# GNN attention layer: leaky ReLU split between ScalarE and a PSUM accumulation, left-row add moved to VectorE, step loop reordered on three engines

A Trainium2 kernel in raw Bass, reviewed for correctness before it was run.

## The reference

~~~python
import numpy as np
import jax
import jax.numpy as jnp
def _softmax(x, axis=-1):
    return jax.nn.softmax(x, axis=axis)
def _gelu(x):
    return jax.nn.gelu(x, approximate=True)
def _silu(x):
    return jax.nn.silu(x)
def _sigmoid(x):
    return jax.nn.sigmoid(x)
def _layernorm(x, axis=-1, eps=1e-05):
    m = jnp.mean(x, axis=axis, keepdims=True)
    v = jnp.var(x, axis=axis, keepdims=True)
    return (x - m) / jnp.sqrt(v + eps)
def _scatter_add(tgt, idx, src, axis=0):
    return tgt.at[idx].add(src)
def _segment_sum(src, seg, n):
    return jax.ops.segment_sum(src, seg, n)
kernel_name = 'mk_gnn_resnorm_d1_gnn_r8_120e50'
def setup_inputs(seed: int=0):
    np.random.seed(seed)
    _w = jnp.asarray
    def _rec_inputs():
        import jax
        import jax.numpy as jnp
        _gk = jax.random.key(seed)
        x = -0.000202 + 1 * jax.random.normal(jax.random.fold_in(_gk, 1), (6250, 128), jnp.float32)
        src = jax.random.randint(jax.random.fold_in(_gk, 2), (100000,), 0, 6250, jnp.int32)
        dst = jnp.minimum((6250 * jax.random.uniform(jax.random.fold_in(_gk, 3), (100000,)) ** 2.0).astype(jnp.int32), 49999)
        _o = jnp.argsort(dst, stable=True)
        src = src[_o]
        dst = dst[_o]
        edge_attr_128 = -8.16379e-05 + 0.999858 * jax.random.normal(jax.random.fold_in(_gk, 12), (100000, 128), jnp.float32)
        return (x, src, dst, edge_attr_128)
    x, src, dst, edge_attr_128 = _rec_inputs()
    def _L0_gnn_setup():
        import jax, jax.numpy as jnp
        import numpy as np
        N, E, D = (6250, 100000, 128)
        SLOPE = 0.2
        key = jax.random.key(seed)
        ks = jax.random.split(key, 8)
        x = jax.random.normal(ks[0], (N, D), dtype=jnp.float32)
        alpha = jax.random.normal(ks[1], (E, D), dtype=jnp.float32)
        Wl = jax.random.normal(ks[2], (D, D), dtype=jnp.float32) / np.sqrt(D).astype(np.float32)
        bl = jax.random.normal(ks[3], (D,), dtype=jnp.float32) * 0.01
        Wr = jax.random.normal(ks[4], (D, D), dtype=jnp.float32) / np.sqrt(D).astype(np.float32)
        br = jax.random.normal(ks[5], (D,), dtype=jnp.float32) * 0.01
        src = jax.random.randint(ks[6], (E,), 0, N, dtype=jnp.int64)
        dst = jax.random.randint(ks[7], (E,), 0, N, dtype=jnp.int64)
        return {'x': x, 'alpha': alpha, 'Wl': Wl, 'bl': bl, 'Wr': Wr, 'br': br, 'src': src, 'dst': dst}
    _L0_gnn_all = _L0_gnn_setup()
    _L0_gnn_in = {k: v for k, v in _L0_gnn_all.items() if k in ('Wl', 'bl', 'Wr', 'br')}
    del _L0_gnn_all
    return {'x': x, 'src': src, 'dst': dst, 'edge_attr_128': edge_attr_128, 'L0_gnn_Wl': _L0_gnn_in['Wl'], 'L0_gnn_bl': _L0_gnn_in['bl'], 'L0_gnn_Wr': _L0_gnn_in['Wr'], 'L0_gnn_br': _L0_gnn_in['br']}
def reference(x, src, dst, edge_attr_128, L0_gnn_Wl, L0_gnn_bl, L0_gnn_Wr, L0_gnn_br):
    import jax
    import jax.numpy as jnp
    def _L0_gnn_ref(x, alpha, Wl, bl, Wr, br, src, dst):
        import jax, jax.numpy as jnp
        import numpy as np
        N, E, D = (6250, 100000, 128)
        SLOPE = 0.2
        n_nodes = x.shape[0]
        hl = x @ Wl.T + bl
        hr = x @ Wr.T + br
        s = (jnp.take(hl, src, axis=0) + jnp.take(hr, dst, axis=0)) * alpha
        s = jnp.where(s >= 0, s, SLOPE * s)
        smax = jax.ops.segment_max(s, dst, num_segments=n_nodes)
        e = jnp.exp(s - jnp.take(smax, dst, axis=0))
        denom = jax.ops.segment_sum(e, dst, num_segments=n_nodes)
        att = e / jnp.take(denom, dst, axis=0)
        msg = jnp.take(x, src, axis=0) * att
        return jax.ops.segment_sum(msg, dst, num_segments=n_nodes)
    x = _layernorm(x + _L0_gnn_ref(x, edge_attr_128, L0_gnn_Wl, L0_gnn_bl, L0_gnn_Wr, L0_gnn_br, src, dst), axis=-1)
    return x
_drawn_inputs = setup_inputs
def setup_inputs(seed=0):
    import zlib
    import numpy as np
    out = dict(_drawn_inputs(seed))
    spreads = {}
    factors = {'L0_gnn_bl': 8.0, 'L0_gnn_br': 8.0}
    for name, (base, spread) in spreads.items():
        noise = np.random.default_rng([zlib.crc32(name.encode()), seed]).standard_normal(out[name].shape)
        drawn = base * np.exp(spread * noise) if base else spread * noise
        out[name] = jnp.asarray(drawn.astype(out[name].dtype))
    for name, factor in factors.items():
        out[name] = (out[name] * factor).astype(out[name].dtype)
    return out
~~~

## The kernel before

This version passed the check below.

Parts that the change does not touch are left out, as marked.

~~~python
def build_gnn_layer(nc, x, src, dst, edge_attr, w_left, b_left, w_right, b_right, out):
    from contextlib import ExitStack
    import concourse.bass as bass
    from concourse import mybir
    f32, i32, bf16 = mybir.dt.float32, mybir.dt.int32, mybir.dt.bfloat16
    ALU = mybir.AluOpType
    ACT = mybir.ActivationFunctionType
    EngineType = mybir.EngineType
    P = 128
    N, D = x.shape
    E = src.shape[0]
    BLOCKS = -(-N // P)
    ROWS_LAST = N - (BLOCKS - 1) * P
    WIDE = 4
    CHUNKS = -(-E // (8 * P)) * 8
    SHORT = CHUNKS * P - E
    CR, SR = CHUNKS // 8, SHORT // 8
    SPLIT = SHORT * (P - 1)
    PAIRS = CHUNKS + BLOCKS - 1
    STEPS = PAIRS // WIDE
    PR = PAIRS // 8
    GE = WIDE * P
    ROW = 2 * D
    SLOTS = 8
    ATTRS = 5
    LINES = 5
    EDGES = 8
    FIRST = 6
    LEAD = 5
    FRONT = 16
    BIG = 1.0e38
    SLOPE = 0.2
    EPS = 1.0e-5
    TINY = 1.0e-15
    FAR = 16384.0
    CW = 2 * P + 1
    CH = 7
    QUAD = 4
    EARLY = 3
    SHARED = 8
    MOST = 4
    QUADS = -(-BLOCKS // QUAD)
    ACC = (BLOCKS + WIDE - 1) * P
    SPARE = ACC
    RECIP = [STEPS - 7, STEPS - 5, STEPS - 4, STEPS - 3, STEPS - 2, STEPS - 1, STEPS]
    READY = [(CH * (c + 1) + CHUNKS - 2) // WIDE for c in range(CH)]
# ... lines 47 to 49 left out
    rows_dram = nc.dram_tensor("gather_rows", [N, ROW], f32, kind="Internal").ap()
    chunk_dram = nc.dram_tensor("chunk_rows", [CHUNKS, CW], i32, kind="Internal").ap()
    line_dram = nc.dram_tensor("step_lines", [STEPS, 5 * GE], bf16, kind="Internal").ap()
    ctx = ExitStack()
    with ctx:
        def sb(name, shape, dt=f32):
            return ctx.enter_context(nc.sbuf_tensor(name, shape, dt))
        def pb(name, shape=(P, 512), dt=f32):
            return ctx.enter_context(nc.psum_tensor(name, list(shape), dt))
        def sem(name):
            return ctx.enter_context(nc.semaphore(name))
# ... lines 61 to 66 left out
        x_all, left_all = table[:, :, 0:D], table[:, :, D:ROW]
        attr = sb("attr", [P, ATTRS, WIDE, D])
        line = sb("line", [P, LINES, GE + 2], bf16)
        edge = sb("edge", [P, EDGES, GE], bf16)
        nodeT = sb("nodeT", [P, P], bf16)
        xg = sb("xg", [P, SLOTS, WIDE, ROW])
        srcT = sb("srcT", [P, PAIRS], i32)
        onehot = sb("onehot", [P, 3, WIDE, P])
        onehotT = sb("onehotT", [P, 2, WIDE * P], bf16)
        v = sb("v", [P, WIDE * D])
        s = sb("s", [P, 2, WIDE, D])
        B = sb("B", [P, 3, GE])
        z = sb("z", [P, 2, GE])
        gap = sb("gap", [P, 2])
        factor = sb("factor", [P, 2])
        had = sb("had", [P, 2, 1])
        ex = sb("ex", [P, 2, 2, WIDE, D])
        step_t = sb("step_t", [P, STEPS * 4], i32)
        step_pe = sb("step_pe", [33, STEPS + 4, 8], i32)
        ident = sb("ident", [P, P])
# ... lines 87 to 121 left out
        hits = xg_f[0:CR, 3072:3072 + PAIRS].bitcast(bf16).rearrange("p (a k) -> p a k", a=2)
        pair_i = attr_f[0:PR, 0:8 * CW].bitcast(i32).rearrange("p (t c) -> p t c", t=8)
        dst_f = flat(ex[:, 0, :, :, :])[0:PR, :].rearrange("p (t e) -> p t e", t=8)
        dst_rows = xg_f[0:CR, 6656:7680].bitcast(i32).rearrange("p (j e) -> p j e", j=8)
        prev_dst = dst_rows[:, :, 0]
        src_f = xg_f[0:PR, 2048:3072].rearrange("p (t e) -> p t e", t=8)
        lines = xg_f[0:PR, 5120:5120 + 5 * GE].bitcast(bf16).rearrange("p (s h e) -> p s h e", s=2, h=5)
        diff = onehot[0:PR, 0:2, :, :].rearrange("p a i n -> p (a i) n")
        rel2 = B[0:PR, 0:2, :].rearrange("p a e -> p (a e)").rearrange("p (t e) -> p t e", t=8)
        sq = s[0:PR, :, :, :].rearrange("p a i d -> p a (i d)")
        halves = lambda a: a.rearrange("p (s j) e -> p s (j e)", s=2)
        y = attr_f[:, 0:2 * CH * D].rearrange("p (c b d) -> p c b d", c=2, b=CH)
        ps_u = [pb("ps_u0"), pb("ps_u1")]
        ps_sT = pb("ps_sT")
        ps_q = pb("ps_q")
        ps_z = pb("ps_z")
        ps_w = pb("ps_w", (P, 2, 512))
        ps_F = pb("ps_F")
        ps_x = [ps_z, ps_F]
# ... lines 141 to 148 left out
        c_set = sem("c_set"); c_id = sem("c_id"); c_iota = sem("c_iota"); c_done = sem("c_done"); node_ok = sem("node_ok"); p_in = sem("p_in"); none_ok = sem("none_ok")
        w_in_s = sem("w_in_s"); b_in_s = sem("b_in_s"); x_in = [sem(f"x_in{i}") for i in range(CH)]
        chunks_out = sem("chunks_out"); hits_ok = sem("hits_ok");
        col_ps = sem("col_ps"); at_ok = sem("at_ok"); pair_in = sem("pair_in"); srcf_ok = sem("srcf_ok")
        rel_ok = sem("rel_ok"); sq_ok = sem("sq_ok"); high_ok = sem("high_ok"); t_ps = sem("t_ps"); src_sb = sem("src_sb"); lines_ok = sem("lines_ok")
        lines_out = sem("lines_out"); more_out = sem("more_out"); step_ok = sem("step_ok"); step_in = sem("step_in")
        right_ps = sem("right_ps"); r_ok = sem("r_ok"); rv_ok = sem("rv_ok"); zero_ok = sem("zero_ok"); edge_set = sem("edge_set"); wT_ps = sem("wT_ps"); wT_sb = sem("wT_sb")
        xT_ps = sem("xT_ps"); xT_sb = sem("xT_sb"); h_ps = sem("h_ps"); left_ok = sem("left_ok"); high_r = sem("high_r"); mid_ps = sem("mid_ps"); mid_r = sem("mid_r"); low_ps = sem("low_ps"); bias_ok = sem("bias_ok"); edge_ok = sem("edge_ok");
        rows_out = [sem(f"rows_out{i}") for i in range(QUADS)]; dv = sem("dv"); const_ok = sem("const_ok")
        spare_ok = sem("spare_ok")
        attr_in = [sem(f"attr_in{i}") for i in range(ATTRS)]
        line_in = [sem(f"line_in{i}") for i in range(LINES)]
        edge_in = [sem(f"edge_in{i}") for i in range(EDGES)]
        rows_in = [sem(f"rows_in{i}") for i in range(SLOTS)]
        q_ps = sem("q_ps"); qT_ps = sem("qT_ps"); oh_ok = sem("oh_ok"); ohT_ok = sem("ohT_ok")
        u_ps = sem("u_ps"); v_ok = sem("v_ok"); s_ok = sem("s_ok"); sT_ps = sem("sT_ps")
        F_ok = sem("F_ok"); B_ok = sem("B_ok"); z_ok = sem("z_ok"); gap_ok = sem("gap_ok"); fixed = sem("fixed"); had_ok = sem("had_ok")
        z_ps = sem("z_ps"); e_ok = sem("e_ok"); e2_ok = sem("e2_ok"); factor_ok = sem("factor_ok"); msg_ok = sem("msg_ok")
        sums_ps = sem("sums_ps"); kept = sem("kept"); rest_ok = sem("rest_ok")
        xf_in = [sem(f"xf_in{i}") for i in range(CH)]
        ratio_ok = sem("ratio_ok"); recip_ok = sem("recip_ok"); near_ok = sem("near_ok"); log_ok = sem("log_ok"); yv_ok = sem("yv_ok"); o_ps = sem("o_ps"); shift_ok = sem("shift_ok")
        stats_ok = sem("stats_ok"); rstd_ok = sem("rstd_ok"); y_ok = sem("y_ok"); var_ok = sem("var_ok"); logs_ok = sem("logs_ok")
        out_s = [sem("out_s0"), sem("out_s1")]
        xf = [xg[:, c, :, :].rearrange("p i d -> p (i d)")[:, 0:CH * D]
              .rearrange("p (b d) -> p b d", b=CH) for c in range(CH)]
        SURE = "the tables are counted on the chip from dst, whose values are nodes"
# ... lines 175 to 179 left out
        LAST = (SPARE, BLOCKS * P, P, BLOCKS * P)
        def has(k):
            return 0 <= k < STEPS
        block = ctx.enter_context(nc.Block())
        @block.sync
        def _(sp):
            sp.dma_start(w_in[:, 0, :], w_left).then_inc(w_in_s, 16)
            sp.dma_start(w_in[:, 1, :], w_right).then_inc(w_in_s, 16)
            for c in range(CH):
# ... lines 189 to 197 left out
                if c == 0:
                    for h, b_in in ((0, b_left), (1, b_right)):
                        sp.dma_start(bias[:, h, :], b_in.rearrange("(a n) -> a n", a=1).broadcast_to([P, D])).then_inc(b_in_s, 16)
                if c == 1:
                    sp.dma_start(chunk_dram[0:SHORT, 0:P], bass.AP(src.tensor, 0, [[P - 1, SHORT], [1, P]])).then_inc(chunks_out, 16)
                    sp.dma_start(chunk_dram[SHORT:CHUNKS, 0:P], src[SPLIT:E].rearrange("(c e) -> c e", e=P)).then_inc(chunks_out, 16)
                    sp.dma_start(chunk_dram[1:SHORT, P:CW], bass.AP(dst.tensor, P - 2, [[P - 1, SHORT - 1], [1, P + 1]]))\
# ... lines 205 to 223 left out
            sp.wait_ge(zero_ok, 1)
            sp.dma_start(step_pe[32:33, 0:STEPS, 0:4].rearrange("a (p s) c -> a p s c", s=2), step_i[:, 1, :, :]).then_inc(step_in, 16)
            sp.dma_start(step_pe[32:33, 4:STEPS + 4, 4:8].rearrange("a (p s) c -> a p s c", s=2), step_i[:, 2, :, :])\
                .then_inc(step_in, 16)
            sp.wait_ge(step_in, 64)
            def attr_of(k):
                first = regs(EngineType.SP, step_t[0:1, 4 * k:4 * k + 4], (E - P,) * 4)
                if k >= ATTRS:
                    sp.wait_ge(v_ok, k - ATTRS + 1)
                for i in range(WIDE):
                    sp.dma_start(attr[:, k % ATTRS, i, :], edge_attr[bass.ds(first[i], P), :])\
                        .then_inc(attr_in[k % ATTRS], 16)
            def edge_of(k):
                if k >= EDGES:
                    sp.wait_ge(q_ps, k - EDGES + 1)
                    sp.wait_ge(qT_ps, k - EDGES + 1)
                if k < FIRST:
                    sp.dma_start(edge[2:6, k, :], lines[k // 2:k // 2 + 1, k % 2, 1:5, :]).then_inc(edge_in[k], 16)
                else:
                    sp.dma_start(edge[2:6, k % EDGES, :], line_dram[k:k + 1, GE:5 * GE].rearrange("a (r e) -> (a r) e", r=4))\
                        .then_inc(edge_in[k % EDGES], 16)
            def line_of(k):
                if k >= LINES:
                    sp.wait_ge(B_ok, k - LINES + 1)
                sp.dma_start(line[:, k % LINES, 0:GE], line_dram[k:k + 1, 0:GE].broadcast_to([P, GE]))\
                    .then_inc(line_in[k % LINES], 16)
# ... lines 250 to 258 left out
            sp.dma_start(line_dram[2 * FRONT:STEPS].rearrange("(p s) c -> p (s c)", s=2),
                         lines[FRONT:PR].rearrange("p s h e -> p (s h e)")).then_inc(more_out, 16)
            attr_of(2)
            sp.wait_ge(lines_out, 16)
# ... lines 263 to 270 left out
            for c in range(CH):
                b0, b1 = c * CH, min((c + 1) * CH, BLOCKS - 1)
                sp.wait_ge(msg_ok, STEPS - SLOTS + 1 + c)
                if c == CH - 1:
                    sp.dma_start(xf[c][0:ROWS_LAST, CH - 1, :], x[(BLOCKS - 1) * P:N, :]).then_inc(xf_in[c], 16)
# ... lines 276 to 289 left out
        def _(pool):
            nc.gpsimd.memset(ident[:, :], 0.0).then_inc(c_id, 1)
            nc.gpsimd.iota(iota_i, [[1, 8], [8, PR]], base=0, channel_multiplier=0).then_inc(c_iota, 1)
            nc.gpsimd.iota(eight_i[:, :], [[1, 8]], base=0, channel_multiplier=8).then_inc(c_iota, 1)
# ... lines 294 to 304 left out
            G = nc.gpsimd
# ... lines 306 to 330 left out
            for k in range(STEPS):
# ... lines 332 to 338 left out
                if k >= SLOTS:
                    pool.wait_ge(msg_ok, k - SLOTS + 1)
                for i in range(WIDE):
                    pool.indirect_dma_start(
                        out=xg[:, k % SLOTS, i, :], out_offset=None, in_=rows_dram,
                        in_offset=bass.IndirectOffsetOnAxis(ap=srcT[:, k * WIDE + i:k * WIDE + i + 1], axis=0),
                    ).then_inc(rows_in[k % SLOTS], 16)
            for c in range(CH):
                cols = slice(c * CH * P, (c + 1) * CH * P)
                pool.wait_ge(recip_ok, c + 1)
                G.tensor_tensor(acc[:, 1, cols], acc[:, 1, cols], recip[:, cols], ALU.mult).then_inc(near_ok, 1)
                G.tensor_tensor(acc[:, 0, cols], acc[:, 0, cols], recip[:, cols], ALU.mult).then_inc(near_ok, 1)
        @block.tensor
        def _(pe):
# ... lines 353 to 355 left out
            for h in range(2):
                nc.tensor.transpose(ps_wT[:, h * D:(h + 1) * D], w_in[:, h, :], ident[:, :]).then_inc(wT_ps, 1)
            def flip(q):
                blocks = range(q * QUAD, min((q + 1) * QUAD, BLOCKS))
# ... lines 360 to 363 left out
                for b in blocks:
                    last = nc.tensor.transpose(ps_x[q % 2][:, (b % QUAD) * P:(b % QUAD + 1) * P],
                                               x_all[:, b, :], ident[:, :])
                last.then_inc(xT_ps, 1)
            def left(q):
                pe.wait_ge(xT_sb, q + 1)
# ... lines 370 to 372 left out
                for i in range(n):
                    last = nc.tensor.matmul(ps_left[q % 2][:, i * D:(i + 1) * D], xT_all[:, q * QUAD + i, :],
                                            wT[:, 0:D], start=(i == 0), stop=(i == n - 1), skip_group_check=True)
                last.then_inc(h_ps, 1)
            def right_of(q):
                if q == 1:
# ... lines 379 to 386 left out
                for i in range(n):
                    last = nc.tensor.matmul(ps_right[q % 4][:, i * D:(i + 1) * D], xT_all[:, q * QUAD + i, :],
                                            wT[:, D:2 * D], start=(i == 0), stop=False, skip_group_check=True)
                last.then_inc(right_ps, 1)
            def less(q, h):
                if h == 0:
# ... lines 393 to 396 left out
                nc.tensor.matmul(ps_right[q % 4][:, 0:n * D], minus_b[:, :], right[:, q * QUAD:q * QUAD + n, h, :],
                                 start=False, stop=(h == 1), skip_group_check=True).then_inc(mid_ps if h == 0 else low_ps, 1)
            def rights(t):
                if t < QUADS:
# ... lines 401 to 405 left out
            def across(tile, t0, bank):
                for t in range(4):
                    last = nc.tensor.transpose(bank[:, t * PR:(t + 1) * PR], tile[:, t0 + t, :], ident[0:PR, 0:PR])
                last.then_inc(t_ps, 1)
            flip(0)
            flip(1)
            pe.wait_ge(wT_sb, 1)
            for q in range(QUADS):
# ... lines 414 to 416 left out
                if q == 2:
                    pe.wait_ge(hits_ok, 8)
                    for t in range(8):
                        last = nc.tensor.matmul(ps_col[0:PR, t:t + 1], hits[:, 1, t * PR:(t + 1) * PR], ones_b[0:CR, 0:1],
                                                start=(t == 0), stop=(t == 7), skip_group_check=True)
                    last.then_inc(col_ps, 1)
            pe.wait_ge(xT_sb, QUADS)
            pe.wait_ge(srcf_ok, 1)
# ... lines 425 to 435 left out
            pe.wait_ge(src_sb, 2)
            pe.wait_ge(spare_ok, 1)
            pe.wait_ge(step_in, 64)
            pe.wait_ge(c_set, 2)
            def opening(c):
                pe.wait_ge(xf_in[c], 16 + 16 * (c == CH - 1))
                if c == 0:
                    pe.wait_ge(v_ok, STEPS)
                if c == 1:
                    pe.wait_ge(z_ok, STEPS)
                    pe.wait_ge(oh_ok, STEPS)
                if c == 2:
                    pe.wait_ge(msg_ok, STEPS)
                if c == 3:
                    pe.wait_ge(kept, STEPS)
                if c >= 4:
                    pe.wait_ge(y_ok, c - 3)
# ... lines 453 to 455 left out
            def products(c):
                pe.wait_ge(ratio_ok, c + 1)
                for bank, b0, n in zip(ps_y[c % 4], (0, QUAD), (QUAD, CH - QUAD)):
                    for i in range(n):
                        at = (c * CH + b0 + i) * P
                        last = nc.tensor.matmul(bank[:, i * D:(i + 1) * D], acc[:, 1, at:at + P],
                                                minus[:, :], start=False, stop=(i == n - 1))
                last.then_inc(o_ps, 1)
            def body(k):
                if has(k + 1):
                    pe.wait_ge(s_ok, k + 2)
                    if k >= 0:
                        pe.wait_ge(z_ok, k + 1)
                    for i in range(WIDE):
                        last = nc.tensor.transpose(ps_sT[:, i * P:(i + 1) * P], s[:, (k + 1) % 2, i, :], ident[:, :])
                    last.then_inc(sT_ps, 1)
                if has(k + 3) or has(k - 1):
                    numbers = regs(EngineType.PE, step_pe[32:33, k + 3, :], (BLOCKS - 1,) * 4 + ((WIDE - 1) * P,) * 4)
                    at, place = numbers[0:4], numbers[4:8]
                if has(k):
                    j = k % EDGES
                    pe.wait_ge(ohT_ok, min(k + 4, STEPS))
                    if k >= 1 and not has(k + 3):
                        pe.wait_ge(oh_ok, k)
                    for i in range(WIDE):
                        last = nc.tensor.matmul(ps_q[:, i * P:(i + 1) * P], edge[:, j, i * P:(i + 1) * P], node[:, :],
                                                start=(i == 0), stop=(i == WIDE - 1), skip_group_check=True)
                    last.then_inc(q_ps, 1)
                if has(k):
                    pe.wait_ge(z_ok, k + 1)
                    if k >= 1:
                        pe.wait_ge(msg_ok, k)
                    for i in range(WIDE):
                        last = nc.tensor.transpose(ps_z[:, i * D:(i + 1) * D], z[:, k % 2, i * P:(i + 1) * P], ident[:, :])
                    last.then_inc(z_ps, 1)
                if has(k + 3):
                    u, j = ps_u[(k + 3) % 2], (k + 3) % SLOTS
                    if k >= -1:
                        pe.wait_ge(v_ok, k + 2)
                    pe.wait_ge(rows_in[j], 64 * ((k + 3) // SLOTS + 1))
                    nc.tensor.matmul(u[:, :], ident[:, :], xg[:, j, :, D:ROW], start=True, stop=False)
                    pe.wait_ge(ohT_ok, k + 4)
                    for i in range(WIDE):
                        for h in range(3):
                            last = nc.tensor.matmul(u[:, i * D:(i + 1) * D], onehotT[:, (k + 3) % 2, i * P:(i + 1) * P],
                                                    right[:, bass.ds(at[i], 1), h, :].rearrange("p a d -> p (a d)"),
                                                    start=False, stop=(i == WIDE - 1 and h == 2))
                    last.then_inc(u_ps, 1)
                if has(k + 4):
                    j = (k + 4) % EDGES
                    pe.wait_ge(edge_in[j], 16 * ((k + 4) // EDGES + 1))
                    if k >= 0:
                        pe.wait_ge(oh_ok, k + 1)
                    elif k >= -3:
                        pe.wait_ge(ohT_ok, k + 4)
                    nc.tensor.matmul(ps_q[:, :], nodeT[:, :], edge[:, j, :], start=True, stop=True).then_inc(qT_ps, 1)
                if has(k - 1):
                    if k == STEPS:
                        opening(1)
                        products(0)
                    pe.wait_ge(oh_ok, k)
                    pe.wait_ge(msg_ok, k)
                    if k >= 2:
                        pe.wait_ge(kept, k - 1)
                    for c in range(2):
                        for i in range(WIDE):
                            columns = ps_w[:, c, 0:P] if i == 0 else ps_w[:, c, bass.ds(place[i], P)]
                            last = nc.tensor.matmul(columns, ex[:, (k - 1) % 2, c, i, :], onehot[:, (k - 1) % 3, i, :],
                                                    start=(i == 0), stop=(i == WIDE - 1), skip_group_check=True)
                    last.then_inc(sums_ps, 1)
                if k == STEPS - 2:
                    opening(0)
            for k in range(-4, STEPS + 1):
                body(k)
            products(1)
            for c in range(2, CH):
                opening(c)
                products(c)
        @block.scalar
        def _(act):
            for r0, r1 in ((1, 33), (33, SR)):
# ... lines 537 to 580 left out
            act.wait_ge(rel_ok, 1)
            nc.scalar.activation(lines[:, :, 1, :], halves(rel2), ACT.Copy, scale=-2.0).then_inc(high_ok, 1)
            act.wait_ge(sq_ok, 1)
            nc.scalar.activation(lines[:, :, 2, :], sq, ACT.Copy).then_inc(high_ok, 1)
            for t in range(6, QUADS + 1):
                pieces(t)
            places = {}
            def body(k):
                if has(k):
                    places[k] = regs(EngineType.Activation, step_t[96:97, 4 * k:4 * k + 4], LAST)
                if has(k):
                    act.wait_ge(z_ps, k + 1)
                    if k >= 2:
                        act.wait_ge(sums_ps, k - 1)
                    nc.scalar.activation(ex[:, k % 2, 0, :, :].rearrange("p i d -> p (i d)"), ps_z[:, :], ACT.Exp)\
                        .then_inc(e_ok, 1)
                    act.wait_ge(B_ok, k + 1)
                    if k >= 2:
                        act.wait_ge(factor_ok, k - 1)
                    nc.scalar.activation(gap[:, k % 2:k % 2 + 1], B[:, (k - 1) % 3, GE - 1:GE], ACT.Relu,
                                         bias=B[:, k % 3, 0:1], scale=-1.0).then_inc(gap_ok, 1)
                    act.wait_ge(e_ok, k + 1)
                    nc.scalar.activation(ps_z[:, :], ps_z[:, :], ACT.Exp).then_inc(e2_ok, 1)
                if has(k + 4):
                    act.wait_ge(qT_ps, k + 5)
                    if k >= -2:
                        act.wait_ge(u_ps, k + 3)
                    nc.scalar.activation(onehotT[:, (k + 4) % 2, :], ps_q[:, :], ACT.Relu, bias=ones[:, 0:1], scale=-1.0)\
                        .then_inc(ohT_ok, 1)
                if has(k - 1):
                    col, new, at, rest = places[k - 1]
                    act.wait_ge(sums_ps, k)
                    act.wait_ge(had_ok, k)
                    for c in range(2):
                        nc.scalar.activation(ps_w[:, c, bass.ds(at, 1)], ps_w[:, c, bass.ds(at, 1)], ACT.Identity,
                                             bias=had[:, c, :]).then_inc(fixed, 1)
                if has(k + 1):
                    act.wait_ge(q_ps, k + 2)
                    if k >= 2:
                        act.wait_ge(sums_ps, k - 1)
                    nc.scalar.activation(onehot[:, (k + 1) % 3, :, :].rearrange("p i n -> p (i n)"), ps_q[:, :], ACT.Relu,
                                         bias=ones[:, 0:1], scale=-1.0).then_inc(oh_ok, 1)
                if has(k - 1):
                    act.wait_ge(fixed, 2 * k)
                    nc.scalar.activation(acc[:, :, bass.ds(rest, (WIDE - 1) * P)], ps_w[:, :, P:WIDE * P], ACT.Copy)\
                        .then_inc(rest_ok, 1)
                    act.wait_ge(rest_ok, k)
                    nc.scalar.activation(acc[:, :, bass.ds(new, P)], ps_w[:, :, bass.ds(at, P)], ACT.Copy).then_inc(kept, 1)
                if has(k):
                    act.wait_ge(gap_ok, k + 1)
                    if k >= 2:
# ... lines 632 to 638 left out
                    nc.scalar.activation(had[:, :, :], acc[:, :, bass.ds(places[k][0], 1)], ACT.Identity,
                                         scale=factor[:, k % 2:k % 2 + 1]).then_inc(had_ok, 1)
            def recips(c):
                cols = slice(c * CH * P, (c + 1) * CH * P)
                nc.scalar.activation(recip[:, cols], acc[:, 0, cols], ACT.Ln, bias=tiny[:, 0:1]).then_inc(log_ok, 1)
                act.wait_ge(log_ok, c + 1)
                nc.scalar.activation(recip[:, cols], recip[:, cols], ACT.Exp, scale=-1.0).then_inc(recip_ok, 1)
            act.wait_ge(step_in, 64)
            act.wait_ge(const_ok, 1)
            act.wait_ge(spare_ok, 1)
            for q in range(QUADS):
                act.wait_ge(rows_out[q], 16)
            for k in range(-4, STEPS + 1):
                body(k)
                for c in range(CH):
                    if RECIP[c] == k:
                        act.wait_ge(u_ps, min(k + 2, STEPS))
                        act.wait_ge(kept, k)
                        recips(c)
            for c in range(CH):
                act.wait_ge(var_ok, c + 1)
                if c >= 2:
                    act.wait_ge(shift_ok, c - 1)
                nc.scalar.activation(logs[:, c % 2, :], mv[:, c % 2, :, 1], ACT.Ln, bias=eps[:, 0:1]).then_inc(logs_ok, 1)
                act.wait_ge(logs_ok, c + 1)
                if c >= 2:
                    act.wait_ge(y_ok, c - 1)
                    act.wait_ge(yv_ok, c - 1)
                nc.scalar.activation(rstd[:, c % 2, :], logs[:, c % 2, :], ACT.Exp, scale=-0.5).then_inc(rstd_ok, 1)
                act.wait_ge(rstd_ok, c + 1)
                act.wait_ge(shift_ok, c + 1)
                if c >= 2:
                    act.wait_ge(out_s[c % 2], 16 * (c // 2))
                for b in range(MOST):
                    last = nc.scalar.activation(y[:, c % 2, b, :], ps_y[c % 4][b // QUAD][:, (b % QUAD) * D:(b % QUAD + 1) * D],
                                                ACT.Identity, bias=shift[:, c % 2, b:b + 1], scale=rstd[:, c % 2, b:b + 1])
                last.then_inc(y_ok, 1)
        @block.vector
        def _(dve):
# ... lines 678 to 682 left out
            V = nc.vector
# ... lines 684 to 699 left out
            def left(q):
                n = min(QUAD, BLOCKS - q * QUAD)
                dve.wait_ge(h_ps, q + 1)
                if q == 0:
                    dve.wait_ge(b_in_s, 32)
                    V.tensor_tensor(both[:, 0, :], bias[:, 0, :], bias[:, 1, :], ALU.add).then_inc(bias_ok, 1)
                    dve.wait_ge(bias_ok, 1)
                V.tensor_tensor(left_all[:, q * QUAD:q * QUAD + n, :], ps_left[q % 2][:, 0:n * D].rearrange("p (i d) -> p i d", i=n),
                                both[:, :, :].broadcast_to([P, n, D]), ALU.add).then_inc(left_ok, 1)
            dve.wait_ge(p_in, 80)
            block_of(small[0:CR, 0, :], small_i, prev_dst, CR)
            chained(V.tensor_tensor(small[0:CR, 1, :], eight_f[0:CR, :], small[0:CR, 0, :], ALU.add))
            for j in range(8):
                if j == 0:
                    V.tensor_scalar(hits[:, 0, :], iota_f[0:CR, :], small[0:CR, 1, 0:1], None, ALU.is_ge).then_inc(hits_ok, 1)
                else:
                    dve.wait_ge(hits_ok, j)
                    V.scalar_tensor_tensor(out=hits[:, j % 2, :], in0=iota_f[0:CR, :], scalar=small[0:CR, 1, j:j + 1],
                                           in1=hits[:, (j - 1) % 2, :], op0=ALU.is_ge, op1=ALU.add).then_inc(hits_ok, 1)
                if j in (3, 6):
                    left(j // 4)
# ... lines 721 to 736 left out
            for q in range(3, QUADS):
                left(q)
                if q == 5:
                    V.memset(step_pe[32:33, 0:4, 4:8], 0)
                    V.memset(step_pe[32:33, STEPS:STEPS + 4, 0:4], 0).then_inc(zero_ok, 1)
            chained(V.memset(lines[:, :, 4, :], 0.0))
            V.tensor_copy(lines[:, :, 4, :].rearrange("p s (j e) -> p s j e", j=4)[:, :, :, P - 1], two(row(7))).then_inc(lines_ok, 1)
# ... lines 744 to 749 left out
            for h in range(2):
                dve.wait_ge(t_ps, 1 + h)
                V.tensor_copy(srcT[:, :].rearrange("e (p t) -> e p t", t=8)[:, :, 4 * h:4 * h + 4],
                              ps_t[h][:, 0:4 * PR].rearrange("e (t p) -> e p t", t=4)).then_inc(src_sb, 1)
            V.tensor_tensor(row(10), dst_f[:, :, 0], row(8), ALU.not_equal)
            chained(V.tensor_tensor(row(9), row(9), chunk, ALU.add))
# ... lines 756 to 770 left out
            chained(V.tensor_tensor(rel2, dst_f, first128[:, :, None].broadcast_to([PR, 8, P]), ALU.subtract))
            V.tensor_scalar(rel2, rel2, -1.0, float(P), ALU.max, ALU.min).then_inc(rel_ok, 1)
            dve.wait_ge(rel_ok, 1)
            V.tensor_tensor(sq, halves(rel2), halves(rel2), ALU.mult).then_inc(sq_ok, 1)
            V.tensor_scalar(lines[:, :, 0, :], halves(diff), -BIG, None, ALU.mult).then_inc(lines_ok, 1)
            dve.wait_ge(high_ok, 2)
            V.tensor_tensor(lines[:, :, 3, :], sq, lines[:, :, 2, :], ALU.subtract).then_inc(lines_ok, 1)
            for q in range(SHARED, QUADS):
                n = min(QUAD, BLOCKS - q * QUAD)
# ... lines 780 to 784 left out
            for q in range(QUADS):
                dve.wait_ge(rows_out[q], 16)
            V.memset(acc[:, :, SPARE:SPARE + 4], 0.0).then_inc(spare_ok, 1)
            dve.wait_ge(spare_ok, 1)
            def ratio(c):
                cols = slice(c * CH * P, (c + 1) * CH * P)
                dve.wait_ge(near_ok, 2 * c + 2)
                V.scalar_tensor_tensor(out=acc[:, 1, cols], in0=acc[:, 0, cols], scalar=-2.0, in1=acc[:, 1, cols],
                                       op0=ALU.add, op1=ALU.mult).then_inc(ratio_ok, 1)
            def body(k):
                if has(k):
                    dve.wait_ge(line_in[k % LINES], 16 * (k // LINES + 1))
                    dve.wait_ge(sT_ps, k + 1)
                    if k >= 1:
                        dve.wait_ge(B_ok, k)
                    V.tensor_tensor_scan(ps_F[:, :], line[:, k % LINES, 0:GE], ps_sT[:, :],
                                         B[:, (k - 1) % 3, GE - 1:GE], ALU.add, ALU.max).then_inc(F_ok, 1)
                if has(k + 1):
                    dve.wait_ge(v_ok, k + 2)
                    V.scalar_tensor_tensor(out=s[:, (k + 1) % 2, :, :].rearrange("p i d -> p (i d)"),
                                           in0=v[:, :], scalar=SLOPE, in1=v[:, :],
                                           op0=ALU.mult, op1=ALU.max).then_inc(s_ok, 1)
                if has(k):
                    dve.wait_ge(F_ok, k + 1)
                    if k >= 2:
                        dve.wait_ge(gap_ok, k - 1)
                    V.tensor_tensor_scan(B[:, k % 3, ::-1], line[:, k % LINES, GE:0:-1], ps_F[:, ::-1], -BIG,
                                         ALU.add, ALU.max).then_inc(B_ok, 1)
                    dve.wait_ge(B_ok, k + 1)
                    if k >= 2:
                        dve.wait_ge(z_ps, k - 1)
                    V.tensor_tensor(z[:, k % 2, :], ps_sT[:, :], B[:, k % 3, :], ALU.subtract).then_inc(z_ok, 1)
                if has(k - 1):
                    if k == STEPS:
                        for c in range(EARLY):
                            ratio(c)
                    dve.wait_ge(e2_ok, k)
                    if k >= 3:
                        dve.wait_ge(sums_ps, k - 2)
                    V.tensor_tensor(ex[:, (k - 1) % 2, 1, :, :], ps_z[:, :].rearrange("p (i d) -> p i d", i=WIDE),
                                    xg[:, (k - 1) % SLOTS, :, 0:D], ALU.mult).then_inc(msg_ok, 1)
                if has(k + 2):
                    j = (k + 2) % ATTRS
                    dve.wait_ge(attr_in[j], 64 * ((k + 2) // ATTRS + 1))
                    dve.wait_ge(u_ps, k + 3)
                    if k >= -1:
                        dve.wait_ge(s_ok, k + 2)
                    V.tensor_tensor(v[:, :], ps_u[(k + 2) % 2][:, :], attr[:, j, :, :].rearrange("p i d -> p (i d)"),
                                    ALU.mult).then_inc(v_ok, 1)
            for k in range(-2, STEPS + 1):
                body(k)
            def shifted(c):
                dve.wait_ge(rstd_ok, c + 1)
                if c >= 2:
                    dve.wait_ge(y_ok, c - 1)
                    dve.wait_ge(yv_ok, c - 1)
                V.scalar_tensor_tensor(out=shift[:, c % 2, :], in0=mv[:, c % 2, :, 0], scalar=-1.0,
                                       in1=rstd[:, c % 2, :], op0=ALU.mult, op1=ALU.mult).then_inc(shift_ok, 1)
            def some(c):
                dve.wait_ge(shift_ok, c + 1)
                if c >= 2:
                    dve.wait_ge(out_s[c % 2], 16 * (c // 2))
                for b in range(MOST, CH):
                    last = V.tensor_scalar(y[:, c % 2, b, :], ps_y[c % 4][b // QUAD][:, (b % QUAD) * D:(b % QUAD + 1) * D],
                                           rstd[:, c % 2, b:b + 1], shift[:, c % 2, b:b + 1], ALU.mult, ALU.add)
                last.then_inc(yv_ok, 1)
            for c in range(CH):
                dve.wait_ge(o_ps, c + 1)
                if c >= 1:
                    dve.wait_ge(var_ok, c)
                for b in range(CH):
                    last = V.bn_stats(stats[:, b, :], ps_y[c % 4][b // QUAD][:, (b % QUAD) * D:(b % QUAD + 1) * D])
                last.then_inc(stats_ok, 1)
                if c + EARLY < CH:
                    ratio(c + EARLY)
# ... lines 860 to 865 left out
                for b in range(CH):
                    last = V.bn_aggr(mv[:, c % 2, b, :], stats[:, b, :])
                last.then_inc(var_ok, 1)
                if c >= 1:
                    some(c - 1)
            shifted(CH - 1)
            some(CH - 1)
_OUTS = [((6250, 128), "float32")]
def kernel(x, src, dst, edge_attr_128, L0_gnn_Wl, L0_gnn_bl, L0_gnn_Wr, L0_gnn_br):
# ... lines 875 to 882 left out
    args = [nc.dram_tensor(n, a.shape, mybir.dt.from_np(a.dtype), kind="ExternalInput").ap()
            for n, a in arrays.items()]
    out = nc.dram_tensor("out", (6250, 128), mybir.dt.float32, kind="ExternalOutput").ap()
# ... lines 886 to 889 left out
~~~

## The change

The change rebalances the per-step pipeline. The leaky ReLU no longer runs as a VectorE pass: ScalarE computes `lift = relu(-0.8 v)`, and TensorE transposes `v` and then `lift` into the same bank, so `ps_sT` receives `v + lift`. The gathered left rows are added to `ps_u` by VectorE instead of by an fp32 identity matmul. `v` becomes double-buffered, `s` disappears, and the work inside each engine's `body(k)` is reordered to shorten the chain through the scans, `z` and the exponentials.

~~~diff
--- before.py
+++ after.py
@@ -72,10 +72,10 @@
         xg = sb("xg", [P, SLOTS, WIDE, ROW])
         srcT = sb("srcT", [P, PAIRS], i32)
         onehot = sb("onehot", [P, 3, WIDE, P])
         onehotT = sb("onehotT", [P, 2, WIDE * P], bf16)
-        v = sb("v", [P, WIDE * D])
-        s = sb("s", [P, 2, WIDE, D])
+        v = sb("v", [P, 2, WIDE, D])
+        lift = sb("lift", [P, WIDE, D])
         B = sb("B", [P, 3, GE])
         z = sb("z", [P, 2, GE])
         gap = sb("gap", [P, 2])
         factor = sb("factor", [P, 2])
@@ -127,9 +127,9 @@
         src_f = xg_f[0:PR, 2048:3072].rearrange("p (t e) -> p t e", t=8)
         lines = xg_f[0:PR, 5120:5120 + 5 * GE].bitcast(bf16).rearrange("p (s h e) -> p s h e", s=2, h=5)
         diff = onehot[0:PR, 0:2, :, :].rearrange("p a i n -> p (a i) n")
         rel2 = B[0:PR, 0:2, :].rearrange("p a e -> p (a e)").rearrange("p (t e) -> p t e", t=8)
-        sq = s[0:PR, :, :, :].rearrange("p a i d -> p a (i d)")
+        sq = v[0:PR, :, :, :].rearrange("p a i d -> p a (i d)")
         halves = lambda a: a.rearrange("p (s j) e -> p s (j e)", s=2)
         y = attr_f[:, 0:2 * CH * D].rearrange("p (c b d) -> p c b d", c=2, b=CH)
         ps_u = [pb("ps_u0"), pb("ps_u1")]
         ps_sT = pb("ps_sT")
@@ -154,15 +154,15 @@
         lines_out = sem("lines_out"); more_out = sem("more_out"); step_ok = sem("step_ok"); step_in = sem("step_in")
         right_ps = sem("right_ps"); r_ok = sem("r_ok"); rv_ok = sem("rv_ok"); zero_ok = sem("zero_ok"); edge_set = sem("edge_set"); wT_ps = sem("wT_ps"); wT_sb = sem("wT_sb")
         xT_ps = sem("xT_ps"); xT_sb = sem("xT_sb"); h_ps = sem("h_ps"); left_ok = sem("left_ok"); high_r = sem("high_r"); mid_ps = sem("mid_ps"); mid_r = sem("mid_r"); low_ps = sem("low_ps"); bias_ok = sem("bias_ok"); edge_ok = sem("edge_ok");
         rows_out = [sem(f"rows_out{i}") for i in range(QUADS)]; dv = sem("dv"); const_ok = sem("const_ok")
-        spare_ok = sem("spare_ok")
+        spare_ok = sem("spare_ok"); h_ok = sem("h_ok")
         attr_in = [sem(f"attr_in{i}") for i in range(ATTRS)]
         line_in = [sem(f"line_in{i}") for i in range(LINES)]
         edge_in = [sem(f"edge_in{i}") for i in range(EDGES)]
         rows_in = [sem(f"rows_in{i}") for i in range(SLOTS)]
         q_ps = sem("q_ps"); qT_ps = sem("qT_ps"); oh_ok = sem("oh_ok"); ohT_ok = sem("ohT_ok")
-        u_ps = sem("u_ps"); v_ok = sem("v_ok"); s_ok = sem("s_ok"); sT_ps = sem("sT_ps")
+        u_ps = sem("u_ps"); v_ok = sem("v_ok"); lift_ok = sem("lift_ok"); sT_ps = sem("sT_ps")
         F_ok = sem("F_ok"); B_ok = sem("B_ok"); z_ok = sem("z_ok"); gap_ok = sem("gap_ok"); fixed = sem("fixed"); had_ok = sem("had_ok")
         z_ps = sem("z_ps"); e_ok = sem("e_ok"); e2_ok = sem("e2_ok"); factor_ok = sem("factor_ok"); msg_ok = sem("msg_ok")
         sums_ps = sem("sums_ps"); kept = sem("kept"); rest_ok = sem("rest_ok")
         xf_in = [sem(f"xf_in{i}") for i in range(CH)]
@@ -462,14 +462,26 @@
                                                 minus[:, :], start=False, stop=(i == n - 1))
                 last.then_inc(o_ps, 1)
             def body(k):
                 if has(k + 1):
-                    pe.wait_ge(s_ok, k + 2)
+                    pe.wait_ge(v_ok, k + 2)
                     if k >= 0:
                         pe.wait_ge(z_ok, k + 1)
+                    for h, part in ((0, v[:, (k + 1) % 2, :, :]), (1, lift)):
+                        if h == 1:
+                            pe.wait_ge(lift_ok, k + 2)
+                        for i in range(WIDE):
+                            last = nc.tensor.matmul(ps_sT[:, i * P:(i + 1) * P], part[:, i, :], ident[:, :],
+                                                    start=(h == 0 and i == 0), stop=(h == 1 and i == WIDE - 1),
+                                                    is_transpose=True, skip_group_check=True)
+                    last.then_inc(sT_ps, 1)
+                if has(k):
+                    pe.wait_ge(z_ok, k + 1)
+                    if k >= 1:
+                        pe.wait_ge(msg_ok, k)
                     for i in range(WIDE):
-                        last = nc.tensor.transpose(ps_sT[:, i * P:(i + 1) * P], s[:, (k + 1) % 2, i, :], ident[:, :])
-                    last.then_inc(sT_ps, 1)
+                        last = nc.tensor.transpose(ps_z[:, i * D:(i + 1) * D], z[:, k % 2, i * P:(i + 1) * P], ident[:, :])
+                    last.then_inc(z_ps, 1)
                 if has(k + 3) or has(k - 1):
                     numbers = regs(EngineType.PE, step_pe[32:33, k + 3, :], (BLOCKS - 1,) * 4 + ((WIDE - 1) * P,) * 4)
                     at, place = numbers[0:4], numbers[4:8]
                 if has(k):
@@ -480,36 +492,22 @@
                     for i in range(WIDE):
                         last = nc.tensor.matmul(ps_q[:, i * P:(i + 1) * P], edge[:, j, i * P:(i + 1) * P], node[:, :],
                                                 start=(i == 0), stop=(i == WIDE - 1), skip_group_check=True)
                     last.then_inc(q_ps, 1)
-                if has(k):
-                    pe.wait_ge(z_ok, k + 1)
-                    if k >= 1:
-                        pe.wait_ge(msg_ok, k)
-                    for i in range(WIDE):
-                        last = nc.tensor.transpose(ps_z[:, i * D:(i + 1) * D], z[:, k % 2, i * P:(i + 1) * P], ident[:, :])
-                    last.then_inc(z_ps, 1)
                 if has(k + 3):
-                    u, j = ps_u[(k + 3) % 2], (k + 3) % SLOTS
+                    u = ps_u[(k + 3) % 2]
                     if k >= -1:
                         pe.wait_ge(v_ok, k + 2)
-                    pe.wait_ge(rows_in[j], 64 * ((k + 3) // SLOTS + 1))
-                    nc.tensor.matmul(u[:, :], ident[:, :], xg[:, j, :, D:ROW], start=True, stop=False)
                     pe.wait_ge(ohT_ok, k + 4)
                     for i in range(WIDE):
                         for h in range(3):
                             last = nc.tensor.matmul(u[:, i * D:(i + 1) * D], onehotT[:, (k + 3) % 2, i * P:(i + 1) * P],
                                                     right[:, bass.ds(at[i], 1), h, :].rearrange("p a d -> p (a d)"),
-                                                    start=False, stop=(i == WIDE - 1 and h == 2))
+                                                    start=(i == 0 and h == 0), stop=(i == WIDE - 1 and h == 2),
+                                                    skip_group_check=True)
                     last.then_inc(u_ps, 1)
-                if has(k + 4):
-                    j = (k + 4) % EDGES
-                    pe.wait_ge(edge_in[j], 16 * ((k + 4) // EDGES + 1))
-                    if k >= 0:
-                        pe.wait_ge(oh_ok, k + 1)
-                    elif k >= -3:
-                        pe.wait_ge(ohT_ok, k + 4)
-                    nc.tensor.matmul(ps_q[:, :], nodeT[:, :], edge[:, j, :], start=True, stop=True).then_inc(qT_ps, 1)
+                if k == STEPS - 1:
+                    opening(0)
                 if has(k - 1):
                     if k == STEPS:
                         opening(1)
                         products(0)
@@ -522,10 +520,16 @@
                             columns = ps_w[:, c, 0:P] if i == 0 else ps_w[:, c, bass.ds(place[i], P)]
                             last = nc.tensor.matmul(columns, ex[:, (k - 1) % 2, c, i, :], onehot[:, (k - 1) % 3, i, :],
                                                     start=(i == 0), stop=(i == WIDE - 1), skip_group_check=True)
                     last.then_inc(sums_ps, 1)
-                if k == STEPS - 2:
-                    opening(0)
+                if has(k + 4):
+                    j = (k + 4) % EDGES
+                    pe.wait_ge(edge_in[j], 16 * ((k + 4) // EDGES + 1))
+                    if k >= 0:
+                        pe.wait_ge(oh_ok, k + 1)
+                    elif k >= -3:
+                        pe.wait_ge(ohT_ok, k + 4)
+                    nc.tensor.matmul(ps_q[:, :], nodeT[:, :], edge[:, j, :], start=True, stop=True).then_inc(qT_ps, 1)
             for k in range(-4, STEPS + 1):
                 body(k)
             products(1)
             for c in range(2, CH):
@@ -600,27 +604,32 @@
                     nc.scalar.activation(gap[:, k % 2:k % 2 + 1], B[:, (k - 1) % 3, GE - 1:GE], ACT.Relu,
                                          bias=B[:, k % 3, 0:1], scale=-1.0).then_inc(gap_ok, 1)
                     act.wait_ge(e_ok, k + 1)
                     nc.scalar.activation(ps_z[:, :], ps_z[:, :], ACT.Exp).then_inc(e2_ok, 1)
-                if has(k + 4):
-                    act.wait_ge(qT_ps, k + 5)
-                    if k >= -2:
-                        act.wait_ge(u_ps, k + 3)
-                    nc.scalar.activation(onehotT[:, (k + 4) % 2, :], ps_q[:, :], ACT.Relu, bias=ones[:, 0:1], scale=-1.0)\
-                        .then_inc(ohT_ok, 1)
+                    act.wait_ge(q_ps, k + 1)
+                    if k >= 3:
+                        act.wait_ge(sums_ps, k - 2)
+                    nc.scalar.activation(onehot[:, k % 3, :, :].rearrange("p i n -> p (i n)"), ps_q[:, :], ACT.Relu,
+                                         bias=ones[:, 0:1], scale=-1.0).then_inc(oh_ok, 1)
+                if has(k + 2):
+                    act.wait_ge(v_ok, k + 3)
+                    if k >= -1:
+                        act.wait_ge(sT_ps, k + 2)
+                    nc.scalar.activation(lift[:, :, :].rearrange("p i d -> p (i d)"),
+                                         v[:, (k + 2) % 2, :, :].rearrange("p i d -> p (i d)"), ACT.Relu, scale=SLOPE - 1.0)                        .then_inc(lift_ok, 1)
                 if has(k - 1):
                     col, new, at, rest = places[k - 1]
                     act.wait_ge(sums_ps, k)
                     act.wait_ge(had_ok, k)
                     for c in range(2):
                         nc.scalar.activation(ps_w[:, c, bass.ds(at, 1)], ps_w[:, c, bass.ds(at, 1)], ACT.Identity,
                                              bias=had[:, c, :]).then_inc(fixed, 1)
-                if has(k + 1):
-                    act.wait_ge(q_ps, k + 2)
-                    if k >= 2:
-                        act.wait_ge(sums_ps, k - 1)
-                    nc.scalar.activation(onehot[:, (k + 1) % 3, :, :].rearrange("p i n -> p (i n)"), ps_q[:, :], ACT.Relu,
-                                         bias=ones[:, 0:1], scale=-1.0).then_inc(oh_ok, 1)
+                if has(k + 4):
+                    act.wait_ge(qT_ps, k + 5)
+                    if k >= -2:
+                        act.wait_ge(u_ps, k + 3)
+                    nc.scalar.activation(onehotT[:, (k + 4) % 2, :], ps_q[:, :], ACT.Relu, bias=ones[:, 0:1], scale=-1.0)\
+                        .then_inc(ohT_ok, 1)
                 if has(k - 1):
                     act.wait_ge(fixed, 2 * k)
                     nc.scalar.activation(acc[:, :, bass.ds(rest, (WIDE - 1) * P)], ps_w[:, :, P:WIDE * P], ACT.Copy)\
                         .then_inc(rest_ok, 1)
@@ -798,23 +807,13 @@
                     if k >= 1:
                         dve.wait_ge(B_ok, k)
                     V.tensor_tensor_scan(ps_F[:, :], line[:, k % LINES, 0:GE], ps_sT[:, :],
                                          B[:, (k - 1) % 3, GE - 1:GE], ALU.add, ALU.max).then_inc(F_ok, 1)
-                if has(k + 1):
-                    dve.wait_ge(v_ok, k + 2)
-                    V.scalar_tensor_tensor(out=s[:, (k + 1) % 2, :, :].rearrange("p i d -> p (i d)"),
-                                           in0=v[:, :], scalar=SLOPE, in1=v[:, :],
-                                           op0=ALU.mult, op1=ALU.max).then_inc(s_ok, 1)
-                if has(k):
                     dve.wait_ge(F_ok, k + 1)
                     if k >= 2:
                         dve.wait_ge(gap_ok, k - 1)
                     V.tensor_tensor_scan(B[:, k % 3, ::-1], line[:, k % LINES, GE:0:-1], ps_F[:, ::-1], -BIG,
                                          ALU.add, ALU.max).then_inc(B_ok, 1)
-                    dve.wait_ge(B_ok, k + 1)
-                    if k >= 2:
-                        dve.wait_ge(z_ps, k - 1)
-                    V.tensor_tensor(z[:, k % 2, :], ps_sT[:, :], B[:, k % 3, :], ALU.subtract).then_inc(z_ok, 1)
                 if has(k - 1):
                     if k == STEPS:
                         for c in range(EARLY):
                             ratio(c)
@@ -823,15 +822,26 @@
                         dve.wait_ge(sums_ps, k - 2)
                     V.tensor_tensor(ex[:, (k - 1) % 2, 1, :, :], ps_z[:, :].rearrange("p (i d) -> p i d", i=WIDE),
                                     xg[:, (k - 1) % SLOTS, :, 0:D], ALU.mult).then_inc(msg_ok, 1)
                 if has(k + 2):
+                    u, j = ps_u[k % 2], (k + 2) % SLOTS
+                    dve.wait_ge(rows_in[j], 64 * ((k + 2) // SLOTS + 1))
+                    dve.wait_ge(u_ps, k + 3)
+                    V.tensor_tensor(u[:, :].rearrange("p (i d) -> p i d", i=WIDE), u[:, :].rearrange("p (i d) -> p i d", i=WIDE),
+                                    xg[:, j, :, D:ROW], ALU.add).then_inc(h_ok, 1)
+                if has(k):
+                    dve.wait_ge(B_ok, k + 1)
+                    if k >= 2:
+                        dve.wait_ge(z_ps, k - 1)
+                    V.tensor_tensor(z[:, k % 2, :], ps_sT[:, :], B[:, k % 3, :], ALU.subtract).then_inc(z_ok, 1)
+                if has(k + 2):
                     j = (k + 2) % ATTRS
                     dve.wait_ge(attr_in[j], 64 * ((k + 2) // ATTRS + 1))
-                    dve.wait_ge(u_ps, k + 3)
-                    if k >= -1:
-                        dve.wait_ge(s_ok, k + 2)
-                    V.tensor_tensor(v[:, :], ps_u[(k + 2) % 2][:, :], attr[:, j, :, :].rearrange("p i d -> p (i d)"),
-                                    ALU.mult).then_inc(v_ok, 1)
+                    dve.wait_ge(h_ok, k + 3)
+                    if k >= 0:
+                        dve.wait_ge(sT_ps, k + 1)
+                    V.tensor_tensor(v[:, k % 2, :, :].rearrange("p i d -> p (i d)"), u[:, :],
+                                    attr[:, j, :, :].rearrange("p i d -> p (i d)"), ALU.mult).then_inc(v_ok, 1)
             for k in range(-2, STEPS + 1):
                 body(k)
             def shifted(c):
                 dve.wait_ge(rstd_ok, c + 1)
~~~

## The check

The check is the build for the chip, then a run in the instruction-level simulator with its race detector on. The run must end, and the outputs must be finite and agree with the reference within bounds. The ways it can end:

A. it passes
B. a data race: two accesses to the same memory (SBUF, PSUM or DRAM) that nothing orders, a PSUM bank conflict among them
C. a semaphore race: a wait that different increments can meet, or an increment or clear that is not ordered with a wait and can change what the wait sees
D. deadlock or hang: instructions wait on each other for ever, whether the build finds the cycle, the simulator stops, or the run times out
E. NaN or inf turns up in an output or on the way
F. wrong values: finite, but they differ from the reference by more than the check allows
G. a read of memory that was never written or still holds another tile's data, or an access out of bounds
H. the build refuses the kernel: no space, an operand or instruction that the hardware rules do not allow, or a check of the builder such as low-precision accumulation
I. the chip stops the program with an error

## The review, before the run

**Algebra.** For v<0, `relu((SLOPE-1)v)` is 0.8|v|, so the sum is 0.2v. For v≥0 it is v. The extra rounding is a few ulp. The scans and `z` read the same `ps_sT`, so the segment maximum still gives exactly 0.

**`ps_sT` accumulation (least trusted).** Eight fp32 matmuls use `is_transpose=True`, with `start` only on h=0, i=0. That start clears the bank's bits. Columns i=1..3 then overwrite, and the `lift` pass must add. The Trainium skill's PSUM page says 1- and 2-byte transposes never accumulate. It also says an fp32 transpose sets its bits, which implies that it adds like a matmul. If the simulator overwrote instead, `ps_sT` would hold only `lift` and the values would be wrong. A builder rule against a non-start transpose is the other risk here.

**`ps_sT` ordering.** The bank is rewritten after `pe.wait_ge(z_ok, k + 1)`, and both earlier readers, the F scan and `z`, precede that increment.

**`v`, two slots.** Step k+2 overwrites step k after `dve.wait_ge(sT_ps, k + 1)`. PE raised that count only after waiting for `lift_ok` of step k, so ScalarE's read is also covered. Steps 0 and 1 need no wait.

**`lift`, one slot.** Step k+2 is written after `act.wait_ge(sT_ps, k + 2)`, when step k+1's transposes are complete. For k=-1 this is sT_ps≥1, which is right.

**`sq` in `v`.** ScalarE's read is closed by `dve.wait_ge(high_ok, 2)`. VectorE's own read precedes the `spare_ok` wait and the first `v` write. SBUF size is unchanged: 512+1024 floats became 1024+512.

**`ps_u`.** PE rewrites the bank after `v_ok >= k+2`, the last reader two steps back. `h_ok` is k+3 after body k, matching its wait. One start clears the bank and the other columns overwrite on clear bits. Each VectorE instruction takes a single PSUM input. The first writes, at steps 0 and 1, now come after `ohT_ok`, so losing PE's `rows_in` wait exposes no preamble user of those banks or of `right`.

**`xg`.** VectorE waits `rows_in[j]` for 64·((k+2)//8+1). Pool refills the slot after `msg_ok`, which follows both VectorE reads of that step. Round counts cannot mix.

**`ps_q` and `onehot`.** The cycle is node product (k), `oh_ok` k+1, edge product (k+4), `ohT_ok` k+5, node product (k+1). Each wait matches, including `min(k + 4, STEPS)` and the tail `oh_ok >= k`. `onehot[k%3]` is reused after `sums_ps >= k-2`, which is step k-3.

**`ps_z`, `z`, `ex`.** The transposes into `ps_z` still wait for `msg_ok >= k`. `z[k%2]` waits for `z_ps >= k-1`. The `ex` waits are unchanged.

**Deadlock.**
- PE's first group needs `z_ok` k+1 from VectorE body k. That needs u_ps k+3 (PE body k-1), e2_ok k (ScalarE body k-1) and sT_ps k+1 (PE body k-1).
- `lift_ok` k+2 comes from ScalarE body k-1, after q_ps k and sT_ps k+1, both from PE body k-1.
- PE's last group needs oh_ok k+1 from ScalarE body k, which needs only z_ps and q_ps of this body and B_ok k+1.
- ScalarE's `fixed` needs the sums group, which asks for oh_ok k, msg_ok k and kept k-1.
- Bodies -4 to 0 also start cleanly by hand. No cycle appears.

**Tail.** STEPS is 208. `opening(0)` now runs in body 207 and needs v_ok 208 (VectorE body 205) and xf_in[0] (msg_ok≥201). `opening(1)` needs z_ok and oh_ok 208, both from body 207. `ratio(0..2)` needs recips issued by body 204.

**Remaining doubt.** Aliases in the omitted lines could still use `v` with its old shape. Nothing shown suggests it.

Chances: A 0.75, B 0.05, C 0.01, D 0.03, E 0.01, F 0.08, G 0.01, H 0.05, I 0.01.

Forecast: A

## The result

The version passed the check.

## An earlier try

An earlier version of this change failed with a data race:

~~~text
RaceCondition: Single-core race (core 0)
READ(z) without proper synchronization with prior op WRITE(z) which is DVE instruction #1332, but this READ is only synchronized with DVE instructions through #1331.
Prior Instruction I-63452 : DVE TensorTensor wait:S[z_ps]>=206 out=[dt.float32@z_set+512:[[1024, 128], [1, 512]]] in=[dt.float32@ps_sT_set:[[512, 128], [1, 512]], dt.float32@B_set:[[1536, 128], [1, 512]]] op=AluOpType.subtract  update:S[z_ok]++1
Current Instruction I-45590 :  PE Matmult wait:S[msg_ok]>=207 out=[dt.float32@ps_z_set:[[512, 128], [1, 128]]] in=[dt.float32@ident_set:[[128, 128], [1, 128]], dt.float32@z_set+512:[[1024, 128], [1, 128]]] start_tensor_calc=True stop_tensor_calc=True is_transpose=True tile_size=(128, 128) tile_position=(0, 0) 
~~~

From that version to this one:

~~~diff
--- before.py
+++ after.py
@@ -469,18 +469,19 @@
                     for h, part in ((0, v[:, (k + 1) % 2, :, :]), (1, lift)):
                         if h == 1:
                             pe.wait_ge(lift_ok, k + 2)
                         for i in range(WIDE):
                             last = nc.tensor.matmul(ps_sT[:, i * P:(i + 1) * P], part[:, i, :], ident[:, :],
                                                     start=(h == 0 and i == 0), stop=(h == 1 and i == WIDE - 1),
                                                     is_transpose=True, skip_group_check=True)
                     last.then_inc(sT_ps, 1)
                 if has(k):
+                    pe.wait_ge(z_ok, k + 1)
                     if k >= 1:
                         pe.wait_ge(msg_ok, k)
                     for i in range(WIDE):
                         last = nc.tensor.transpose(ps_z[:, i * D:(i + 1) * D], z[:, k % 2, i * P:(i + 1) * P], ident[:, :])
                     last.then_inc(z_ps, 1)
                 if has(k + 3) or has(k - 1):
                     numbers = regs(EngineType.PE, step_pe[32:33, k + 3, :], (BLOCKS - 1,) * 4 + ((WIDE - 1) * P,) * 4)
                     at, place = numbers[0:4], numbers[4:8]
                 if has(k):
~~~

## Why

**The `z` read, which the earlier try decides.** VectorE writes `z` with `.then_inc(z_ok, 1)`, and PE transposes `z[:, k % 2, ...]` into `ps_z`. The only difference between the failing version and this one is `pe.wait_ge(z_ok, k + 1)` at the head of that group.

On most trips the line repeats a wait. The preceding group, under `if has(k + 1):`, already executes `pe.wait_ge(z_ok, k + 1)` for k ≥ 0. CHUNKS is 784 and BLOCKS is 49, so PAIRS is 832, STEPS is 208, and the last trip with `has(k)` is k = 207. There `has(208)` is false and the first group is skipped with its wait.

The tool text names that trip. The PE instruction waits `S[msg_ok]>=207`, which is `pe.wait_ge(msg_ok, k)` at k = 207. The `z` write waits `S[z_ps]>=206`, which is `k - 1`. Its slot is `z_set+512`, which is 207 % 2.

`msg_ok` could not stand in for `z_ok`. In the new VectorE body the message product comes before `z`. At k = 207 the block between them is off because `has(209)` is false, so the message product is the instruction just before `z`. The report agrees: synchronised through #1331, with the write at #1332. In the old order `z` stood before the message product, so the reordering also removed that incidental cover.

**Accumulation in `ps_sT`.** The sum v + lift needs the second pass to add. The flag `start=(h == 0 and i == 0)` clears the bank once. The other three columns of `v` then overwrite on clear bits, and `lift` lands on set bits. With `start=(h == 0)`, each of the four starts would clear the whole bank's bits, and columns 0 to 2 would end as `lift` alone. That is by the PSUM rule; not run. The values agreed with the reference, so the simulator adds for an fp32 transpose without a start.

**Single-slot `lift`.** ScalarE writes step k+2 after `act.wait_ge(sT_ps, k + 2)`, and that count means step k+1's transposes are done. For k ≥ 0 the earlier `act.wait_ge(z_ps, k + 1)` in the same body already implies that count, because PE issues the `ps_z` group after the `ps_sT` group. At k = -1 no such wait runs, and waiting for one less there would let ScalarE overwrite rows PE is still reading (by reading; not run).

**Two slots of `v`.** Step k+2 replaces step k after `dve.wait_ge(sT_ps, k + 1)`. PE raises that count only after `pe.wait_ge(lift_ok, k + 2)` of its own trip, so the one wait covers both PE's and ScalarE's reads of the old slot.

**`ps_u` and `xg`.** PE rewrites a bank after `pe.wait_ge(v_ok, k + 2)`, and VectorE's `v` multiply is its last reader. The next group opens with `start=(i == 0 and h == 0)`, so the VectorE sum left there is not added to. VectorE now waits on `rows_in[j]` itself before its add. Pool refills the slot only after `msg_ok`, which VectorE raises after both of its reads of that step.

**Not settled.** Aliases and preamble users of these banks in the omitted lines cannot be checked by reading; only the passing run speaks for them. The report of the earlier try shows one race, so it says nothing of other accesses; the passing run does.

## On a chip

Nothing shown ran on a chip. The PSUM page of the Trainium skill says 1- and 2-byte transposes never accumulate and that an fp32 transpose sets its bits, but it reports no measurement of an fp32 transpose adding without a start, which the whole leaky ReLU now rests on.

## The review in hindsight

The forecast was right. The deciding step was to treat the `ps_sT` accumulation as the main risk and to argue that an fp32 transpose "sets its bits, which implies that it adds like a matmul". The passing values bear that out in the simulator. The step-by-step waits for `v`, `lift` and `ps_u` also hold.

There is one real gap. The `z` entry says "The transposes into `ps_z` still wait for `msg_ok >= k`" and gives the slot-reuse wait on `z_ps`. It never says what orders PE's read after VectorE's write of `z`. The line that does so, `pe.wait_ge(z_ok, k + 1)` under `if has(k):`, appears in the review only in its other copy, under `if has(k + 1):`, for `ps_sT`.

The earlier try shows that the two copies are not interchangeable. With the second one missing, the review's `z` entry would have read the same and would have missed a race at trip 207. Evaluating both guards at k = STEPS - 1 and placing the message product before `z` in VectorE's new body would have closed the point by reading.

## What to carry to other kernels

When a reordered pipeline has the same wait in two guarded groups, evaluate every guard on the first and last trips before calling one copy redundant; the race reported for the earlier try was on the trip where `has(k)` held and `has(k + 1)` was false. After instructions move within one engine, check again which writes each of its semaphores covers, since a count raised earlier in the body no longer vouches for what now follows it. When several column groups share a PSUM bank and are summed in passes, set the start flag on just the first matmul issued into that bank and those quadrants, because a start clears the written-bits of the whole bank over the quadrants it writes.
